# A change to a kernel

A Trainium2 kernel in raw Bass. Each change is traced through the code before it is run; then its result is given, and at the end why.

## The inputs

From the reference program:

~~~python
kernel_name = 'mk_pixart_resid_d2_seqx_r8_27b010'
~~~

The reference program's inputs, by name, type and shape:

~~~text
x: float32 [16, 128, 128]
ctx_1024: float32 [16, 128, 128]
condB_tau: float32 [16]
fside_BxS2_0: float32 [16, 128]
L0_xcond_Wq: float32 [128, 128]
L0_xcond_bq: float32 [128]
L0_xcond_Wk: float32 [128, 128]
L0_xcond_bk: float32 [128]
L0_xcond_Wv: float32 [128, 128]
L0_xcond_bv: float32 [128]
L0_xcond_Wo: float32 [128, 128]
L0_xcond_bo: float32 [128]
L0_ffn_Wg: float32 [128, 8]
L0_ffn_W1: float32 [8, 128, 512]
L0_ffn_b1: float32 [8, 512]
L0_ffn_W2: float32 [8, 512, 128]
L0_ffn_b2: float32 [8, 128]
L1_xcond_Wq: float32 [128, 128]
L1_xcond_bq: float32 [128]
L1_xcond_Wk: float32 [128, 128]
L1_xcond_bk: float32 [128]
L1_xcond_Wv: float32 [128, 128]
L1_xcond_bv: float32 [128]
L1_xcond_Wo: float32 [128, 128]
L1_xcond_bo: float32 [128]
L1_ffn_Wg: float32 [128, 8]
L1_ffn_bg: float32 [8]
L1_ffn_W1: float32 [8, 128, 512]
L1_ffn_b1: float32 [8, 512]
L1_ffn_W2: float32 [8, 512, 128]
L1_ffn_b2: float32 [8, 128]
~~~

## The kernel

This version passes the check below. Parts that the changes do not touch are left out, as marked.

~~~python
from contextlib import ExitStack
import numpy as np
import concourse.bass as bass
from concourse import mybir
F32 = mybir.dt.float32
F32R = mybir.dt.float32r
ALU = mybir.AluOpType
ACT = mybir.ActivationFunctionType
AX = mybir.AxisListType
P = 128
LAYERS = 2
BATCHES = 16
GROUP = 4
GROUPS = BATCHES // GROUP
GT = GROUP * P
TOKENS = BATCHES * P
HEADS = 16
HD = P // HEADS
HG = 4
HROWS = P // HG
UNITS = HG
EXPERTS = 8
FF = 512
FC = FF // P
LN_EPS = 1e-5
GATE_EPS = 1e-12
SOFTMAX_SCALE = 1.0 / float(np.sqrt(HD))
MISC_BANKS = 3
H_BANKS = 2
VW = 16
HW = 32
Y_BANKS = 2
ROW_ONE, ROW_MAX = 3 * HD, 3 * HD + 2
B1_ROWS = EXPERTS * FC
MISC = ("wT", "rT", "ctxT", "xT1", "qp", "kp", "vp", "qs", "ks", "mT", "pT", "oT", "wo", "xT2", "lg", "gT",
        "acc")
def attention_order(layer):
    def piece(g, *names):
        return [(n, layer, g) if isinstance(n, str) else (n[0], layer, g, n[1]) for n in names]
    if layer == 0:
        yield from piece(0, "ln1a", "ctxT", "wT", "rT", "ln1b")
    else:
        yield from piece(0, "ln1a", "ln1b")
    yield from piece(0, "xT1", "kp", "qp", *[(k, j) for k in ("ks", "qs") for j in range(HG)], "vp")
    grouped = [("ln1a", -7, 0), ("ln1b", -7, 2), ("xT1", -7, 3), ("kp", -5, 2), ("qp", -5, 3), ("vp", -3, 3)]
    grouped += [((k, j), at, j) for j in range(HG) for k, at in (("ks", -4), ("qs", -3))]
    grouped += [("ctxT", -5, 0)] if layer == 0 else []
    single = [("wT", 0, 3), ("w0", 2, 3)] if layer == 0 else []
    done = [("ln2a", 6, 0), ("ln2b", 6, 2), ("xT2", 6, 3), ("lg", 7, 2), ("lg2", 8, 0), ("lg3", 8, 1), ("gT", 8, 3)]
    for s in range(-2, BATCHES + 2):
        between = [[] for _ in range(UNITS)]
        if 2 <= s < BATCHES + 2:
            for i, name in ((0, "pT"), (2, "oT"), (3, "wo")):
                between[i].append((name, layer, s - 2))
        for g in range(GROUPS):
            for name, at, i in (grouped if g else []) + done:
                if s == max(g * GROUP + at, -2):
                    between[i] += piece(g, name)
        for name, at, i in single:
            if s == at:
                between[i].append((name, int(name == "wT"), 0))
        for i in range(UNITS):
            if s + 2 < BATCHES:
                yield ("A", layer, s + 2, i)
            if 0 <= s < BATCHES and i:
                yield ("B", layer, s, i - 1)
            if i == 2 and 0 <= s + 1 < BATCHES:
                yield ("mT", layer, s + 1)
            if 1 <= s <= BATCHES:
                yield ("PV", layer, s - 1, i)
            yield from between[i]
        if 0 <= s < BATCHES:
            yield ("B", layer, s, UNITS - 1)
ATTENTION = [list(attention_order(layer)) for layer in range(LAYERS)]
def slots_of(layer):
    last, g = EXPERTS // 2 - 1, GROUPS - 1
    slots = {(0, -1, 0): [("pT", layer, BATCHES - 1)], (0, -1, 1): [("oT", layer, BATCHES - 1)],
             (0, -1, 2): [("wo", layer, BATCHES - 1)], (0, -1, 3): [("ln2a", layer, g)]}
    for k, c, kind in ((0, 0, "ln2b"), (0, 1, "xT2"), (0, 2, "lg"), (1, 0, "lg2"), (1, 1, "lg3"), (1, 2, "gT")):
        slots[(0, k, c)] = [(kind, layer, g)]
    for k in range(GROUPS - 1):
        slots[(last, GROUPS + 1 + k, 3)] = [("acc", layer, k)]
    if layer + 1 < LAYERS:
        for k, c, kind in ((1, 0, "kp"), (1, 1, "vp"), (6, 0, "ln1a"), (6, 1, "ln1b"), (6, 2, "xT1"), (7, 0, "qp")):
            slots[(last, k, c)] = [(kind, layer + 1, 0)]
        for j in range(HG):
            slots.setdefault((last, 7, j), []).append(("ks", layer + 1, 0, j))
    return slots
SLOTS = [slots_of(layer) for layer in range(LAYERS)]
IN_SLOTS = {piece for slots in SLOTS for pieces in slots.values() for piece in pieces}
ORDER = [[piece for piece in order if piece not in IN_SLOTS] for order in ATTENTION]
SEQUENCE = []
for layer_ in range(LAYERS):
    SEQUENCE += ORDER[layer_] + [p for at in sorted(SLOTS[layer_]) for p in SLOTS[layer_][at]]
    SEQUENCE += [("acc", layer_, GROUPS - 1)]
MISC_USE = {piece: n for n, piece in enumerate(p for p in SEQUENCE if p[0] in MISC)}
def build(nc, gates_dram, x, ctx_in, tau, delta, wts, b1, bqk, bv, bo, wg, bg, w1, w2, b2, out):
    stack = ExitStack()
    with stack:
        def sb(name, shape, dt=F32):
            return stack.enter_context(nc.sbuf_tensor(name, shape, dt))
        def sem(name):
            return stack.enter_context(nc.semaphore(name))
        def f32(ap):
            return ap.bitcast(F32)
        X = sb("X", [P, BATCHES, P])
        ctx_raw = sb("ctx_raw", [P, BATCHES, P])
        ctx_hi, ctx_lo = sb("ctx_hi", [P, TOKENS], F32R), sb("ctx_lo", [P, TOKENS], F32R)
        xt_hi, xt_lo = sb("xt_hi", [P, TOKENS], F32R), sb("xt_lo", [P, TOKENS], F32R)
        w_hi, w_lo = sb("w_hi", [P, LAYERS, 4, P], F32R), sb("w_lo", [P, LAYERS, 4, P], F32R)
        cols = sb("cols", [P, P])
        B2_ROW = LAYERS * (B1_ROWS + 2)
        N_ROWS = B2_ROW + LAYERS * EXPERTS
        ident = sb("ident", [P, P])
        ident_r = sb("ident_r", [P, P], F32R)
        one_cols = sb("one_cols", [P, 2])
        sel_q_hi, sel_q_lo = sb("sel_q_hi", [P, HG, P], F32R), sb("sel_q_lo", [P, HG, P], F32R)
        sel_k_hi, sel_k_lo = sb("sel_k_hi", [P, HG, P], F32R), sb("sel_k_lo", [P, HG, P], F32R)
        tau_sc = sb("tau_sc", [P, BATCHES])
        tau_raw = sb("tau_raw", [P, BATCHES])
        k_extra = sb("k_extra", [P, TOKENS], F32R)
        bv_all, bo_all = sb("bv_all", [P, LAYERS, P]), sb("bo_all", [P, LAYERS, P])
# ... lines 123 to 134 left out
        q2 = sb("q2", [P, 2, HG, P], F32R)
        probs = sb("probs", [P, 2, UNITS, HG, P])
        w_raw, rows_raw = probs[:, 0:LAYERS, 0, :, :], probs[:, 0, 1, 0, :]
        delta_raw, delta_sc = probs[0:BATCHES, 0, 1, 1, :], probs[0:BATCHES, 0, 1, 2, :]
        delta_hi, delta_lo = probs[0:BATCHES, 1, 1, 0, :], probs[0:BATCHES, 1, 1, 1, :]
        v_sb = sb("v_sb", [P, 2, GROUP, HEADS, VW])
        heads_t = sb("heads_t", [P, HG * P])
# ... lines 142 to 150 left out
        before = cmp_ge
        rank = sb("rank", [P, GROUP, EXPERTS])
        gates = sb("gates", [P, GROUP, EXPERTS])
        gates_t = ctx_raw[0:EXPERTS, :, :].rearrange("p b d -> p (b d)")
        hidden = probs[:, 0, 0:2, :, :].rearrange("p s j l -> p s (j l)")
        gate_all = probs[:, 1, 0:2, :, :].rearrange("p s j l -> p s (j l)")
        weighted = sb("weighted", [P, 2, GT])
        def acc(g):
            return probs[:, g // 2, 2 + g % 2, :, :].rearrange("p j l -> p (j l)")
        w1_raw, w2_raw = sb("w1_raw", [P, 2, FF]), sb("w2_raw", [P, 2, FC, P])
        w1_hi, w1_lo = sb("w1_hi", [P, 2, FF], F32R), sb("w1_lo", [P, 2, FF], F32R)
        w2_hi, w2_lo = sb("w2_hi", [P, 2, FC, P], F32R), sb("w2_lo", [P, 2, FC, P], F32R)
        bank = [stack.enter_context(nc.psum_tensor(f"bank{n}", [P, 512], F32)) for n in range(8)]
        a_bank, b_bank, pv_bank, misc_bank = bank[0:2], bank[2:4], bank[4], bank[5:8]
        h_bank, y_bank = bank[0:2], bank[2:4]
        in_small = sem("in_small")
# ... lines 167 to 178 left out
        xn_ready, bo_added = sem("xn_ready"), sem("bo_added")
# ... lines 180 to 183 left out
        pv_full, pv_free, attn_ready = sem("pv_full"), sem("pv_free"), sem("attn_ready")
# ... lines 185 to 195 left out
        weighted_ready, acc_ready = sem("weighted_ready"), sem("acc_ready")
        def hidden_part(part, slot):
            return big[:, slot, part, :, :]
        def q_tile(g):
            return big[:, g % 2, 0, :, :]
        def k_tile(g):
            return big[:, g % 2, 1, :, :]
        def misc(piece):
            n = MISC_USE[piece]
            return misc_bank[n % MISC_BANKS], n
        def wait_full(eng, n):
            eng.wait_ge(misc_full, n + 1)
        def wait_done(eng, piece):
            n = MISC_USE[piece]
            eng.wait_ge(misc_done[n % MISC_BANKS], n // MISC_BANKS + 1)
        def done(n):
            return misc_done[n % MISC_BANKS]
        UPL = BATCHES * UNITS
        HPL = EXPERTS * GROUPS * FC
        YPL = EXPERTS * GROUPS
        block = stack.enter_context(nc.Block())
        @block.sync
        def _(sp):
            def load_tokens(g):
                bs = slice(g * GROUP, (g + 1) * GROUP)
                sp.dma_start(X[:, bs, :], x[bs].rearrange("b t d -> t b d")).then_inc(in_x[g], 16)
                if g:
                    sp.dma_start(ctx_raw[:, bs, :], ctx_in[bs].rearrange("b t d -> t b d")).then_inc(in_ctx[g], 16)
            def load_weights(layer):
                for k in range(4):
                    sp.dma_start(w_raw[:, layer, k, :], wts[layer][k]).then_inc(in_w[layer], 16)
# ... lines 227 to 231 left out
            def load_expert(layer, e, slot):
                sp.dma_start(w1_raw[:, slot, :], w1[layer][e]).then_inc(w_load[slot], 16)
                sp.dma_start(w2_raw[:, slot, :, :], w2[layer][e].rearrange("(c p) d -> p c d", p=P)).then_inc(w_load[slot], 16)
# ... lines 235 to 240 left out
            for layer in range(LAYERS):
                sp.dma_start(bo_all[:, layer, :], bo[layer].partition_broadcast(P)).then_inc(in_small, 16)
                sp.dma_start(bv_all[:, layer, :], bv[layer].partition_broadcast(P)).then_inc(in_small, 16)
                sp.dma_start(wg_raw[:, layer, :], wg[layer]).then_inc(in_small, 16)
            sp.dma_start(bg_all[:, :], bg.partition_broadcast(P)).then_inc(in_small, 16)
            for layer in range(LAYERS):
                for b in range(BATCHES):
# ... lines 248 to 250 left out
                    if b % GROUP == 0:
                        for j in range(HG):
                            wait_done(sp, ("ks", layer, b // GROUP, j))
                    if n >= 2:
                        sp.wait_ge(a_full, (n - 1) * UNITS)
# ... lines 256 to 266 left out
                def store_gates(g):
                    wait_done(sp, ("gT", layer, g))
                    ts = slice(g * GT, (g + 1) * GT)
                    sp.dma_start(gates_dram[layer][:, ts], gates_t[:, ts]).then_inc(gates_out, 16)
                def spread_gates(it, slot, g):
                    u = slot * GROUPS + g
                    sp.wait_ge(y_free, it * (2 * GROUPS) + (layer * YPL + u + 1))
                    sp.dma_start(gate_all[:, u % 2, :],
                                 gates_dram[layer][it * 2 + slot, g * GT:(g + 1) * GT].partition_broadcast(P))\
                      .then_inc(gate_all_ready[u % 2], 16)
                def expert_pair(it):
                    for slot in range(2):
                        for g in range(GROUPS):
                            if isinstance(it, int) and it == 0 and slot == 0:
                                if g == GROUPS - 1:
                                    store_gates(g)
                                sp.wait_ge(gates_out, 16 * (layer * GROUPS + max(g + 1, GROUPS - 1)))
                            if g == 0:
                                last = isinstance(it, int) and it == EXPERTS // 2 - 1
                                if not last or layer + 1 < LAYERS:
                                    sp.wait_ge(w2_ready, it * 2 + (layer * EXPERTS + slot + 1))
                                    if last:
                                        load_expert(layer + 1, slot, slot)
                                    else:
                                        load_expert(layer, it * 2 + (2 + slot), slot)
                            spread_gates(it, slot, g)
                sp.wait_ge(pv_full, (layer + 1) * BATCHES)
                for g in range(GROUPS - 1):
                    store_gates(g)
# ... lines 296 to 299 left out
            for g in range(GROUPS):
                wait_done(sp, ("acc", LAYERS - 1, g))
                bs = slice(g * GROUP, (g + 1) * GROUP)
                sp.dma_start(out[bs].rearrange("b t d -> t b d"), X[:, bs, :]).then_inc(out_done, 16)
            sp.wait_ge(out_done, 16 * GROUPS)
        @block.gpsimd
        def _(pool):
# ... lines 307 to 310 left out
                               base=0, pattern=[[-1, P]], channel_multiplier=1).then_inc(ident_ready, 1)
            pool.memset(minus_half[:, :], -0.5)
            for sel in (sel_q_hi, sel_q_lo, sel_k_hi, sel_k_lo):
                pool.memset(f32(sel[:, :, :]), 0.0).then_inc(const_ready, 1)
            pool.memset(f32(k_extra[:, :]), 0.0).then_inc(const_ready, 1)
            def late_constants():
                pool.memset(lower[:, :, :], 1.0).then_inc(pool_step, 1)
                pool.wait_ge(pool_step, 2)
                pool.affine_select(out=lower[:, :, :], in_=lower[:, :, :], compare_op=ALU.is_gt, fill=0.0, base=0,
                                   pattern=[[1, EXPERTS], [-1, EXPERTS]], channel_multiplier=0).then_inc(const_ready, 1)
                pool.memset(f32(max_cols[:, :, :]), 0.0).then_inc(const_ready, 1)
                pool.memset(f32(k_apart[:, :, :, :, :]), 0.0).then_inc(const_ready, 1)
            steps = [2]
            def chained(ins):
                steps[0] += 1
                ins.then_inc(pool_step, 1)
                pool.wait_ge(pool_step, steps[0])
            def run(piece):
                layer = piece[1]
                kind, g = piece[0], piece[2]
                if kind in ("ln1a", "ln2a"):
                    if LN_INDEX[piece] == 0:
                        pool.wait_ge(const_ready, ZERO_EXTRA)
                    pool.wait_ge(var_ready, LN_INDEX[piece] + 1)
                    pool.tensor_tensor(rstd[:, :], var_eps[:, :], minus_half[:, :], ALU.pow).then_inc(rstd_ready, 1)
                    if LN_INDEX[piece] == 0:
                        late_constants()
                if kind == ("vp" if layer == 0 and g == 0 else "ln1b"):
                    pool.wait_ge(xn_ready, LN_INDEX[("ln1a", layer, g)] + 1)
                    if g == 0 and layer == 0:
                        pool.wait_ge(in_small, 16 * N_SMALL)
                    bs = slice(g * GROUP, (g + 1) * GROUP)
                    pool.tensor_tensor(X[:, bs, :], X[:, bs, :],
                                       bo_all[:, layer, :].unsqueeze(1).broadcast_to([P, GROUP, P]),
                                       ALU.add).then_inc(bo_added, 1)
                if kind == "lg":
                    pool.wait_ge(compared, layer * GROUPS + g + 1)
                    for t in range(GROUP):
                        ins = pool.tensor_tensor(cmp_low[:, t, :, :], cmp_ge[:, t, :, :], lower[:, :, :], ALU.mult)
                    chained(ins)
                    for t in range(GROUP):
                        ins = pool.tensor_tensor(before[:, t, :, :], lower[:, :, :].rearrange("p a c -> p c a"),
                                                 cmp_low[:, t, :, :].rearrange("p a c -> p c a"), ALU.subtract)
                    chained(ins)
                    pool.tensor_tensor(before[:, :, :, :], before[:, :, :, :], cmp_low[:, :, :, :],
                                       ALU.add).then_inc(before_ready, 1)
                if kind in ("kp", "qp"):
                    k = int(kind == "qp")
                    n = SPLIT_INDEX[piece]
                    if n >= 2:
                        last = ("qs" if k else "ks", *SPLITS[n - 2][1:], HG - 1)
                        wait_full(pool, MISC_USE[last])
                    pool.wait_ge(part_hi_ready, n + 1)
                    pool.tensor_tensor(part_lo[:, k, :], full[:, k, :], f32(part_hi[:, k, :]),
                                       ALU.subtract).then_inc(part_lo_ready, 1)
            def slot_pieces(it, k, c):
                if isinstance(it, int):
                    for piece in SLOTS[layer].get((it, k, c), ()):
                        run(piece)
            for layer in range(LAYERS):
                for piece in ORDER[layer]:
                    run(piece)
                pairs, per = EXPERTS // 2, 2 * GROUPS
                if layer:
                    wait_full(pool, MISC_USE[("acc", layer - 1, GROUPS - 1)])
                def split_odd(it, slot, g, c):
                    u = slot * GROUPS + g
                    pool.wait_ge(hh_ready, it * (per * FC) + (layer * HPL + u * FC + c + 1))
                    pool.tensor_tensor(hidden_part(1, u % 2)[:, c, :], hidden[:, c % 2, :],
                                       f32(hidden_part(0, u % 2)[:, c, :]), ALU.subtract).then_inc(pl_ready, 1)
                def accumulate(it, slot, g):
                    u = slot * GROUPS + g
                    pool.wait_ge(y_free, it * per + (layer * YPL + u + 1 + Y_BANKS))
                    pool.wait_ge(acc_ready, it * per + (layer * (YPL + 1) + u + 1))
                    pool.tensor_tensor(acc(g), acc(g), weighted[:, u % 2, :], ALU.add).then_inc(acc_ready, 1)
                def expert_pair(it):
                    units = [(it, slot, g) for slot in range(2) for g in range(GROUPS)]
                    follow = units[1:] + ([] if isinstance(it, int) and it == EXPERTS // 2 - 1 else [(it + 1, 0, 0)])
                    for k, unit in enumerate(units):
                        for c in range(FC):
                            if k < len(follow) and c % 2:
                                split_odd(*follow[k], c)
                            slot_pieces(it, k, c)
                        accumulate(*unit)
                for c in range(FC):
                    if c % 2:
                        split_odd(0, 0, 0, c)
                    slot_pieces(0, -1, c)
                pool.wait_ge(pv_full, (layer + 1) * BATCHES)
                pool.memset(probs[:, :, 2:4, :, :], 0.0).then_inc(acc_ready, 1)
                expert_pair(0)
                with pool.Fori(1, pairs - 1) as it:
                    expert_pair(it)
                expert_pair(pairs - 1)
        @block.tensor
        def _(pe):
            def claim(piece):
                b, n = misc(piece)
                if n >= MISC_BANKS:
                    pe.wait_ge(misc_done[n % MISC_BANKS], n // MISC_BANKS)
                return b
            def product(dst, hi, lo, rhi, rlo):
                pe.matmul(dst, hi, rhi, start=True, stop=False)
                pe.matmul(dst, hi, rlo, start=False, stop=False)
                return pe.matmul(dst, lo, rhi, start=False, stop=True)
            def tokens(b):
                return slice(b * P, (b + 1) * P)
            pe.wait_ge(ident_ready, 1)
            def run(piece):
                layer = piece[1]
                kind = piece[0]
                g = b = piece[2]
                grp = slice(g * GT, (g + 1) * GT)
                if kind == "wT":
                    pe.wait_ge(in_w[layer], 16 * 4)
                    dst = claim(piece)
                    for k in range(4):
                        last = pe.transpose(dst[:, k * P:(k + 1) * P], w_raw[:, layer, k, :], ident[:, :])
                    last.then_inc(misc_full, 1)
                elif kind == "rT":
                    pe.wait_ge(in_rows, 16 * 4 * LAYERS)
                    dst = claim(piece)
                    pe.transpose(dst[:, 0:N_ROWS], rows_raw[0:N_ROWS, :], ident[0:N_ROWS, 0:N_ROWS]).then_inc(misc_full, 1)
                elif kind == "ctxT":
                    pe.wait_ge(in_ctx[g], 16)
                    dst = claim(piece)
                    for t in range(GROUP):
                        last = pe.transpose(dst[:, tokens(t)], ctx_raw[:, g * GROUP + t, :], ident[:, :])
                    last.then_inc(misc_full, 1)
                elif kind in ("xT1", "xT2"):
                    pe.wait_ge(xn_ready, LN_INDEX[("ln" + kind[2] + "a", layer, g)] + 1)
                    dst = claim(piece)
                    for t in range(GROUP):
                        last = pe.transpose(dst[:, tokens(t)], xn[:, t, :], ident[:, :])
                    last.then_inc(misc_full, 1)
                elif kind == "kp":
                    wait_done(pe, ("wT", layer, 0))
                    wait_done(pe, ("ctxT", 0, g))
                    dst = claim(piece)
                    product(dst[:, :], w_hi[:, layer, 1, :], w_lo[:, layer, 1, :],
                            ctx_hi[:, grp], ctx_lo[:, grp]).then_inc(misc_full, 1)
                elif kind == "qp":
                    wait_done(pe, ("xT1", layer, g))
                    dst = claim(piece)
                    product(dst[:, :], w_hi[:, layer, 0, :], w_lo[:, layer, 0, :],
                            xt_hi[:, grp], xt_lo[:, grp]).then_inc(misc_full, 1)
                elif kind == "vp":
                    dst = claim(piece)
                    for t in range(GROUP):
# ... lines 460 to 463 left out
                elif kind in ("qs", "ks"):
                    j = piece[3]
                    k = int(kind == "qs")
                    if j == 0:
                        pe.wait_ge(part_lo_ready, SPLIT_INDEX[("qp" if k else "kp", layer, g)] + 1)
                        pe.wait_ge(sel_ready, 1)
                    dst = claim(piece)
# ... lines 471 to 478 left out
                elif kind == "A":
# ... lines 480 to 482 left out
                    if b % GROUP == 0 and i == 0:
                        for j in range(HG):
                            wait_done(pe, ("qs", layer, grp_, j))
                    if n >= 2:
                        pe.wait_ge(a_free, n - 1)
# ... lines 488 to 515 left out
                elif kind == "PV":
# ... lines 517 to 519 left out
                    if i == 0:
                        if b == 0 and layer == 0:
                            pe.wait_ge(sel_ready, 2)
                        if b % GROUP == 0:
                            wait_done(pe, ("vp", layer, b // GROUP))
                        pe.wait_ge(pv_free, layer * BATCHES + b)
                    for j in range(HG):
# ... lines 527 to 529 left out
                    if i == UNITS - 1:
                        last.then_inc(pv_full, 1)
                elif kind == "pT":
                    pe.wait_ge(pv_free, layer * BATCHES + b + 1)
# ... lines 534 to 546 left out
                elif kind == "lg":
                    wait_done(pe, ("xT2", layer, g))
                    dst = claim(piece)
                    for t in range(GROUP):
# ... lines 551 to 554 left out
                elif kind == "gT":
# ... lines 556 to 559 left out
                    last.then_inc(misc_full, 1)
                elif kind == "acc":
                    pe.wait_ge(acc_ready, (layer + 1) * (YPL + 1) - GROUPS + g + 1)
                    dst = claim(piece)
                    for t in range(GROUP):
                        last = pe.transpose(dst[:, tokens(t)], acc(g)[:, tokens(t)], ident[:, :])
                    last.then_inc(misc_full, 1)
            def slot_pieces(it, k, c):
                if isinstance(it, int):
                    for piece in SLOTS[layer].get((it, k, c), ()):
                        run(piece)
            for layer in range(LAYERS):
                if layer > 0:
                    pe.wait_ge(h_free, layer * HPL + H_BANKS)
                    pe.wait_ge(y_free, layer * YPL + Y_BANKS)
                for piece in ORDER[layer]:
                    run(piece)
                pe.wait_ge(a_free, (layer + 1) * UPL)
                pe.wait_ge(b_free, (layer + 1) * UPL)
                def hidden_chunk(it, slot, g, c):
                    n = (slot * GROUPS + g) * FC + c
                    if g == 0 and c == 0:
                        pe.wait_ge(w1_ready, it * 2 + (layer * EXPERTS + slot + 1))
                    pe.wait_ge(h_free, it * (2 * GROUPS * FC) + (layer * HPL + n + 1))
                    dst = h_bank[c % H_BANKS][:, :]
                    cs, ts = slice(c * P, (c + 1) * P), slice(g * GT, (g + 1) * GT)
                    product(dst, w1_hi[:, slot, cs], w1_lo[:, slot, cs], xt_hi[:, ts], xt_lo[:, ts]).then_inc(h_full, 1)
                def output_part(it, slot, g, c):
                    u = slot * GROUPS + g
                    if g == 0 and c == 0:
                        pe.wait_ge(w2_ready, it * 2 + (layer * EXPERTS + slot + 1))
                    if c == 0:
                        pe.wait_ge(y_free, it * (2 * GROUPS) + (layer * YPL + u + 1))
                    ready = (hl_ready, pl_ready)[c % 2]
                    pe.wait_ge(ready, it * (GROUPS * FC) + (layer * HPL // 2 + (u * FC + c) // 2 + 2))
                    dst = y_bank[u % 2][:, :]
                    hi, lo = hidden_part(0, u % 2)[:, c, :], hidden_part(1, u % 2)[:, c, :]
                    pe.matmul(dst, w2_hi[:, slot, c, :], hi, start=(c == 0), stop=False)
                    pe.matmul(dst, w2_lo[:, slot, c, :], hi, start=False, stop=False)
                    last = pe.matmul(dst, w2_hi[:, slot, c, :], lo, start=False, stop=(c == FC - 1))
                    if c == FC - 1:
                        last.then_inc(y_full, 1)
                def expert_pair(it):
                    units = [(it, slot, g) for slot in range(2) for g in range(GROUPS)]
                    follow = units[1:] + ([] if isinstance(it, int) and it == EXPERTS // 2 - 1 else [(it + 1, 0, 0)])
                    for k, unit in enumerate(units):
                        for c in range(FC):
                            if k < len(follow):
                                hidden_chunk(*follow[k], c)
                            output_part(*unit, c)
                            slot_pieces(it, k, c)
                for c in range(FC):
                    hidden_chunk(0, 0, 0, c)
                    slot_pieces(0, -1, c)
                expert_pair(0)
                with pe.Fori(1, EXPERTS // 2 - 1) as it:
                    expert_pair(it)
                expert_pair(EXPERTS // 2 - 1)
                run(("acc", layer, GROUPS - 1))
        @block.scalar
        def _(act):
            act.sem_inc(h_free, H_BANKS)
            act.dma_start(ctx_raw[:, 0:GROUP, :], ctx_in[0:GROUP].rearrange("b t d -> t b d")).then_inc(in_ctx[0], 16)
            for layer in range(LAYERS):
                act.dma_start(rows_raw[layer * B1_ROWS:(layer + 1) * B1_ROWS, :],
                              b1[layer].rearrange("e (c p) -> (e c) p", p=P)).then_inc(in_rows, 16)
                for k in range(2):
                    r = LAYERS * B1_ROWS + 2 * layer + k
                    act.dma_start(rows_raw[r:r + 1, :], bqk[layer][k].rearrange("(a n) -> a n", a=1)).then_inc(in_rows, 16)
                r = B2_ROW + layer * EXPERTS
                act.dma_start(rows_raw[r:r + EXPERTS, :], b2[layer]).then_inc(in_rows, 16)
            hi_target = {"wT": lambda p: w_hi[:, p[1], :, :].rearrange("p k n -> p (k n)"),
                         "ctxT": lambda p: ctx_hi[:, p[2] * GT:(p[2] + 1) * GT],
                         "xT1": lambda p: xt_hi[:, p[2] * GT:(p[2] + 1) * GT],
                         "xT2": lambda p: xt_hi[:, p[2] * GT:(p[2] + 1) * GT],
                         "oT": lambda p: attn_hi[:, p[2] % 2, :]}
            def hi_part(piece):
                src, n = misc(piece)
                wait_full(act, n)
                dst = hi_target[piece[0]](piece)
                act.activation(dst, src[:, 0:dst.shape[1]], ACT.Copy).then_inc(hi_ready, 1)
            def split_weights(k, slot):
                raw, hi = ((w1_raw, w1_hi), (w2_raw, w2_hi))[k]
                src, dst = raw[:, slot], hi[:, slot]
                if k:
                    src, dst = (a.rearrange("p c d -> p (c d)") for a in (src, dst))
                act.activation(dst, src, ACT.Copy).then_inc(w_hi_ready, 1)
            def run(piece):
                layer = piece[1]
                kind = piece[0]
# ... lines 650 to 652 left out
                elif kind == "rT":
                    src, n = misc(piece)
                    wait_full(act, n)
                    act.activation(cols[:, 0:N_ROWS], src[:, 0:N_ROWS], ACT.Copy).then_inc(done(n), 1)
                elif kind == "w0":
                    act.wait_ge(w_load[0], 32)
                    for k in range(2):
                        split_weights(k, 0)
                elif kind in ("kp", "qp"):
                    k = int(kind == "qp")
                    n = SPLIT_INDEX[piece]
                    if n >= 2:
                        wait_full(act, MISC_USE[("qs" if k else "ks", *SPLITS[n - 2][1:], HG - 1)])
                    act.wait_ge(full_ready, n + 1)
                    act.activation(part_hi[:, k, :], full[:, k, :], ACT.Copy).then_inc(part_hi_ready, 1)
                elif kind == "ks":
                    src, n = misc(piece)
                    wait_full(act, n)
                    if g == 0 and piece[3] == 0:
                        act.wait_ge(sel_ready, 1)
                    act.activation(k_tile(g)[:, piece[3], :], src[:, :], ACT.Identity,
                                   bias=one_cols[:, 1:2]).then_inc(done(n), 1)
                elif kind == "mT":
                    src, n = misc(piece)
                    wait_full(act, n)
                    act.activation(q2[:, b % 2, :, :].rearrange("p j l -> p (j l)"), src[:, :],
                                   ACT.Copy).then_inc(done(n), 1)
                elif kind == "qs":
                    src, n = misc(piece)
# ... lines 682 to 684 left out
                    act.activation(q_tile(g)[:, piece[3], :], src[:, :], ACT.Identity,
                                   bias=one_cols[:, 0:1]).then_inc(done(n), 1)
                elif kind == "B":
                    i = piece[3]
                    n = layer * UPL + b * UNITS + i
                    act.wait_ge(b_full, n + 1)
                    if i == 0 and layer * BATCHES + b >= 2:
                        act.wait_ge(pv_full, layer * BATCHES + b - 1)
                    act.activation(probs[:, b % 2, i, :, :].rearrange("p j l -> p (j l)"), b_bank[n % 2][:, :],
                                   ACT.Exp).then_inc(b_free, 1)
                elif kind == "PV" and piece[3] == UNITS - 1:
                    act.wait_ge(pv_full, layer * BATCHES + b + 1)
                    if layer * BATCHES + b >= 1:
                        lb = layer * BATCHES + b - 1
# ... lines 699 to 703 left out
                elif kind == "gT":
                    src, n = misc(piece)
                    wait_full(act, n)
                    act.activation(gates_t[:, g * GT:(g + 1) * GT], src[0:EXPERTS, :], ACT.Copy).then_inc(done(n), 1)
            def slot_pieces(it, k, c):
                if isinstance(it, int):
                    for piece in SLOTS[layer].get((it, k, c), ()):
                        run(piece)
# ... lines 712 to 715 left out
                def expert_pair(it):
                    per = 2 * GROUPS
                    last_pair = isinstance(it, int) and it == EXPERTS // 2 - 1
                    for slot in range(2):
                        for g in range(GROUPS):
                            u = slot * GROUPS + g
                            if g >= 2 and not (slot and last_pair and layer + 1 == LAYERS):
                                loads = (layer * EXPERTS // 2 + slot + 1) * 32
                                act.wait_ge(w_load[1 - slot], it * 32 + loads)
                                act.wait_ge(y_full, it * per + (layer * YPL + slot * GROUPS + 1))
                                split_weights(g - 2, 1 - slot)
                            for c in range(FC):
                                n = u * FC + c
                                act.wait_ge(h_full, it * (per * FC) + (layer * HPL + n + 1))
                                act.wait_ge((hl_ready, pl_ready)[c % 2],
                                            it * (per * FC // 2) + ((layer * HPL + n) // 2 + 1))
                                act.sem_inc(act_step, 1)
                                col = it * (2 * FC) + (layer * B1_ROWS + slot * FC + c)
                                act.activation(hidden[:, c % 2, :], h_bank[c % H_BANKS][:, :], func,
                                               bias=cols[:, bass.ds(col, 1)]).then_inc(h_free, 1)
                                slot_pieces(it, u - 1, c)
                    if last_pair:
                        for c in range(FC):
                            slot_pieces(it, per - 1, c)
# ... lines 740 to 744 left out
        def _(dve):
            steps = [0]
            def chained(ins):
                steps[0] += 1
                ins.then_inc(dve_step, 1)
                dve.wait_ge(dve_step, steps[0])
# ... lines 751 to 758 left out
            def lo_part(piece):
                src, n = misc(piece)
                hi, lo = split_target[piece[0]](piece)
                hi_count[0] += 1
                dve.wait_ge(hi_ready, hi_count[0])
                dve.tensor_tensor(lo, src[:, 0:hi.shape[1]], f32(hi), ALU.subtract).then_inc(done(n), 1)
            def scores_constants():
                dve.wait_ge(in_delta, 16 * 2)
# ... lines 767 to 782 left out
            def other_constants():
                dve.memset(v_sb[:, :, :, :, :], 0.0).then_inc(dve_step, 1)
                steps[0] += 1
                dve.wait_ge(in_small, 16 * N_SMALL)
                chained(dve.tensor_copy(wg_hi[:, :, :], wg_raw[:, :, :]))
                dve.tensor_tensor(wg_lo[:, :, :], wg_raw[:, :, :], f32(wg_hi[:, :, :]), ALU.subtract)
                dve.memset(v_sb[:, :, :, :, HD:HD + 1], 1.0)
                dve.memset(pv_bank[:, :], 0.0).then_inc(sel_ready, 1)
                dve.wait_ge(const_ready, N_CONST)
            def split_weights(k, slot):
                raw, hi, lo, ready = ((w1_raw, w1_hi, w1_lo, w1_ready), (w2_raw, w2_hi, w2_lo, w2_ready))[k]
                dve.tensor_tensor(lo[:, slot], raw[:, slot], f32(hi[:, slot]), ALU.subtract).then_inc(ready, 1)
            top, total, rtotal, picked, guarded, rpicked = (gsmall[:, k, :] for k in range(6))
            def over_experts(a):
                return a.unsqueeze(2).broadcast_to([P, GROUP, EXPERTS])
            by_head = max_cols[:, :, :].rearrange("p j (i r) -> p i j r", r=HROWS)
            def run(piece):
                layer = piece[1]
                kind = piece[0]
                g = b = piece[2]
                bs = slice(g * GROUP, (g + 1) * GROUP)
                if kind in ("ln1a", "ln2a"):
                    if kind == "ln1a":
                        if layer:
                            wait_done(dve, ("acc", layer - 1, g))
                        else:
                            dve.wait_ge(in_x[g], 16)
# ... lines 810 to 853 left out
                elif kind == "vp":
# ... lines 855 to 858 left out
                    for t in range(GROUP):
                        ins = dve.tensor_tensor(
                            v_sb[:, g % 2, t, :, 0:HD], src[:, t * P:(t + 1) * P].rearrange("p (h e) -> p h e", e=HD),
                            bv_all[:, layer, :].rearrange("p (h e) -> p h e", e=HD), ALU.add)
                    ins.then_inc(done(n), 1)
                elif kind == "A":
                    i = piece[3]
                    n = layer * UPL + b * UNITS + i
                    dve.wait_ge(a_full, n + 1)
                    dve.tensor_reduce(neg_max[:, b % 2, i * HG:(i + 1) * HG],
                                      a_bank[n % 2][:, :].rearrange("p (j s) -> p j s", s=P),
                                      AX.X, ALU.max, negate=True).then_inc(a_free, 1)
                    if i == UNITS - 1:
                        dve.wait_ge(a_free, n + 1)
# ... lines 873 to 879 left out
                elif kind == "pT":
# ... lines 881 to 884 left out
                    dve.tensor_tensor(attn[:, :].rearrange("p (h e) -> p h e", e=HD), pv[:, :, 0:HD],
                                      rec[:, :].unsqueeze(2).broadcast_to([P, HEADS, HD]), ALU.mult)\
                        .then_inc(done(n), 1)
                elif kind == "wo":
                    src, n = misc(piece)
                    wait_full(dve, n)
                    if b % GROUP == 0:
                        dve.wait_ge(bo_added, layer * GROUPS + b // GROUP + 1)
                    dve.tensor_tensor(X[:, b, :], src[:, 0:P], X[:, b, :], ALU.add).then_inc(done(n), 1)
                    if b % GROUP == GROUP - 1:
                        wait_done(dve, piece)
                elif kind == "lg":
# ... lines 897 to 902 left out
                    else:
                        ins = dve.tensor_copy(logits[:, :, :], logit_src)
                    ins.then_inc(done(n), 1)
                    wait_done(dve, piece)
                    chained(dve.tensor_reduce(top, logits[:, :, :], AX.X, ALU.max))
# ... lines 908 to 913 left out
                elif kind == "lg2":
# ... lines 915 to 925 left out
                    chained(dve.scalar_tensor_tensor(out=numer[:, :, :], in0=rank[:, :, :], scalar=1.5,
                                                     in1=weight[:, :, :], op0=ALU.is_lt, op1=ALU.mult))
                elif kind == "lg3":
                    chained(dve.tensor_reduce(picked, numer[:, :, :], AX.X, ALU.add))
                    chained(dve.tensor_scalar(guarded, picked, GATE_EPS, None, ALU.max))
                    chained(dve.reciprocal(rpicked, guarded))
                    dve.tensor_tensor(gates[:, :, :], numer[:, :, :], over_experts(rpicked), ALU.mult)\
                       .then_inc(gates_ready, 1)
                elif kind == "acc":
                    src, n = misc(piece)
                    wait_full(dve, n)
                    dve.tensor_tensor(X[:, bs, :], src[:, :].rearrange("p (b d) -> p b d", d=P), X[:, bs, :],
                                      ALU.add).then_inc(done(n), 1)
                    wait_done(dve, piece)
            def slot_pieces(it, k, c):
                if isinstance(it, int):
                    for piece in SLOTS[layer].get((it, k, c), ()):
                        run(piece)
            for layer in range(LAYERS):
                for piece in ORDER[layer]:
                    run(piece)
                per = 2 * GROUPS
                def split_hidden(it, slot, g, c):
                    u = slot * GROUPS + g
                    n = layer * HPL + u * FC + c
                    dve.wait_ge(h_free, it * (per * FC) + (n + 1 + H_BANKS))
                    dve.tensor_copy(hidden_part(0, u % 2)[:, c, :], hidden[:, c % 2, :]).then_inc(hh_ready, 1)
                    if c % 2 == 0:
                        dve.wait_ge(hh_ready, it * (per * FC) + (n + 1))
                        dve.tensor_tensor(hidden_part(1, u % 2)[:, c, :], hidden[:, c % 2, :],
                                          f32(hidden_part(0, u % 2)[:, c, :]), ALU.subtract).then_inc(hl_ready, 1)
                def weigh_output(it, slot, g):
                    u = slot * GROUPS + g
                    dve.wait_ge(y_full, it * per + (layer * YPL + u + 1))
                    dve.wait_ge(gate_all_ready[u % 2], it * (16 * GROUPS) + 16 * (layer * YPL // 2 + u // 2 + 1))
                    dve.wait_ge(acc_ready, it * per + (layer * (YPL + 1) + u + 0))
                    column = cols[:, bass.ds(it * 2 + (B2_ROW + layer * EXPERTS + slot), 1)]
                    dve.scalar_tensor_tensor(out=weighted[:, u % 2, :], in0=y_bank[u % 2][:, :], scalar=column,
                                             in1=gate_all[:, u % 2, :], op0=ALU.add, op1=ALU.mult).then_inc(y_free, 1)
                def expert_pair(it):
                    units = [(it, slot, g) for slot in range(2) for g in range(GROUPS)]
                    follow = units[1:] + ([] if isinstance(it, int) and it == EXPERTS // 2 - 1 else [(it + 1, 0, 0)])
                    for k, unit in enumerate(units):
                        for c in range(FC):
                            if k < len(follow):
                                split_hidden(*follow[k], c)
                            slot_pieces(it, k, c)
                        weigh_output(*unit)
                        if k % GROUPS in (1, 2) and not (k >= GROUPS and len(follow) < len(units) and layer + 1 == LAYERS):
                            matrix, ahead = k % GROUPS - 1, k // GROUPS
                            dve.wait_ge(w_hi_ready, it * 4 + (layer * 2 * EXPERTS + 3 + 2 * ahead + matrix))
                            split_weights(matrix, 1 - ahead)
                for c in range(FC):
                    split_hidden(0, 0, 0, c)
                    slot_pieces(0, -1, c)
                expert_pair(0)
                with dve.Fori(1, EXPERTS // 2 - 1) as it:
                    expert_pair(it)
                expert_pair(EXPERTS // 2 - 1)
                run(("acc", layer, GROUPS - 1))
LNS = [p for p in SEQUENCE if p[0] in ("ln1a", "ln2a")]
LN_INDEX = {p: n for n, p in enumerate(LNS)}
SPLITS = [p for p in SEQUENCE if p[0] in ("kp", "qp")]
SPLIT_INDEX = {p: n for n, p in enumerate(SPLITS)}
N_SMALL = 3 * LAYERS + 1
ZERO_SEL = 4
ZERO_EXTRA = ZERO_SEL + 1
N_CONST = ZERO_EXTRA + 3
def kernel(**inputs):
    import concourse.bacc as bacc
    from concourse.bass_utils import run_bass_kernel_spmd
    nc = bacc.Bacc("TRN2", target_bir_lowering=False, num_devices=1)
    arrays, aps = {}, {}
    for name, value in inputs.items():
        a = np.ascontiguousarray(value)
        arrays[f"in_{name}"] = a
        aps[name] = nc.dram_tensor(f"in_{name}", a.shape, mybir.dt.from_np(a.dtype), kind="ExternalInput").ap()
    out = nc.dram_tensor("out_x", (BATCHES, P, P), F32, kind="ExternalOutput").ap()
    def both(part, names):
        return [[aps[f"L{layer}_{part}_{n}"] for n in names] for layer in range(LAYERS)]
    def each(name):
        return [aps[f"L{layer}_{name}"] for layer in range(LAYERS)]
    gates_dram = [nc.dram_tensor(f"gates{layer}", (EXPERTS, TOKENS), F32).ap() for layer in range(LAYERS)]
    build(nc, gates_dram, aps["x"], aps["ctx_1024"], aps["condB_tau"], aps["fside_BxS2_0"],
          both("xcond", ("Wq", "Wk", "Wv", "Wo")), each("ffn_b1"), both("xcond", ("bq", "bk")),
          each("xcond_bv"), each("xcond_bo"), each("ffn_Wg"), aps["L1_ffn_bg"], each("ffn_W1"), each("ffn_W2"),
          each("ffn_b2"), out)
# ... lines 1013 to 1015 left out
~~~

## The check

Each version is built for the chip and then run in the instruction-level simulator with its race detector on. The run must end, and the outputs must be finite and agree with the reference within bounds. A version can fail by a data race, a semaphore race, a deadlock, NaN or inf, wrong values, a read of memory that it has not written, or a refusal by the build. The simulator fills memory that was never written with NaN and refuses most reads of bytes that still belong to an earlier tile. The race detector takes semaphore waits and drains, with what follows from them, as order. Queue order serves between TensorE's matmuls and transposes, except in the row-tile case below; on another engine it does not order a compute instruction's write after an earlier compute instruction's read, whatever the distance. It also counts as data races, when nothing orders them, two engines on one PSUM bank and 32-partition quadrant, reads included; two matmuls from different row tiles of one tiling mode into one bank and quadrant; and two Pool instructions in which different Q7 cores both read or both write the same 16 partitions, the cores being counted from each operand's start partition. A wait on an engine's compute instruction covers its earlier compute instructions. Most reads of SBUF or PSUM bytes last written under another tensor's name are refused, padding included.

## Change 1, to the kernel above

~~~diff
--- before.py
+++ after.py
@@ -41,11 +41,19 @@
         yield from piece(0, "ln1a", "ctxT", "wT", "rT", "ln1b")
     else:
         yield from piece(0, "ln1a", "ln1b")
-    yield from piece(0, "xT1", "kp", "qp", *[(k, j) for k in ("ks", "qs") for j in range(HG)], "vp")
-    grouped = [("ln1a", -7, 0), ("ln1b", -7, 2), ("xT1", -7, 3), ("kp", -5, 2), ("qp", -5, 3), ("vp", -3, 3)]
+    yield from piece(0, "xT1", "kp", "qp")
+    yield from piece(1, "ln1a")
+    yield from piece(0, *[(k, j) for k in ("ks", "qs") for j in range(HG)])
+    yield from piece(1, "ln1b")
+    grouped = [("ln1a", -7, 0), ("ln1b", -7, 2), ("bo", -7, 2), ("xT1", -7, 3), ("kp", -5, 2), ("qp", -5, 3), ("vp", -3, 3)]
     grouped += [((k, j), at, j) for j in range(HG) for k, at in (("ks", -4), ("qs", -3))]
     grouped += [("ctxT", -5, 0)] if layer == 0 else []
-    single = [("wT", 0, 3), ("w0", 2, 3)] if layer == 0 else []
+    second = [("xT1", -2, 0), ("kp", -2, 3), ("qp", -1, 0), ("vp", 1, 3)]
+    second += [(("ks", j), at, i) for j, (at, i) in enumerate(((-1, 1), (-1, 3), (0, 0), (0, 1)))]
+    second += [(("qs", j), at, i) for j, (at, i) in enumerate(((0, 2), (0, 3), (1, 0), (1, 1)))]
+    second += [("ctxT", -2, 2)] if layer == 0 else []
+    singles = [(-2, 1, ("vp", layer, 0)), (-2, 2, ("bo", layer, 0)), (-1, 0, ("bo", layer, 1))]
+    singles += [(0, 3, ("wT", 1, 0)), (2, 3, ("w0", 0, 0))] if layer == 0 else [(-1, 2, ("acc", layer - 1, GROUPS - 1))]
     done = [("ln2a", 6, 0), ("ln2b", 6, 2), ("xT2", 6, 3), ("lg", 7, 2), ("lg2", 8, 0), ("lg3", 8, 1), ("gT", 8, 3)]
     for s in range(-2, BATCHES + 2):
         between = [[] for _ in range(UNITS)]
@@ -53,12 +61,15 @@
             for i, name in ((0, "pT"), (2, "oT"), (3, "wo")):
                 between[i].append((name, layer, s - 2))
         for g in range(GROUPS):
-            for name, at, i in (grouped if g else []) + done:
-                if s == max(g * GROUP + at, -2):
+            for name, at, i in (grouped if g > 1 else []) + done:
+                if s == g * GROUP + at:
                     between[i] += piece(g, name)
-        for name, at, i in single:
+        for name, at, i in second:
             if s == at:
-                between[i].append((name, int(name == "wT"), 0))
+                between[i] += piece(1, name)
+        for at, i, single in singles:
+            if s == at:
+                between[i].append(single)
         for i in range(UNITS):
             if s + 2 < BATCHES:
                 yield ("A", layer, s + 2, i)
@@ -76,12 +87,12 @@
     last, g = EXPERTS // 2 - 1, GROUPS - 1
     slots = {(0, -1, 0): [("pT", layer, BATCHES - 1)], (0, -1, 1): [("oT", layer, BATCHES - 1)],
              (0, -1, 2): [("wo", layer, BATCHES - 1)], (0, -1, 3): [("ln2a", layer, g)]}
-    for k, c, kind in ((0, 0, "ln2b"), (0, 1, "xT2"), (0, 2, "lg"), (1, 0, "lg2"), (1, 1, "lg3"), (1, 2, "gT")):
+    for k, c, kind in ((0, 1, "ln2b"), (0, 3, "xT2"), (1, 0, "lg"), (1, 1, "lg2"), (1, 2, "lg3"), (1, 3, "gT")):
         slots[(0, k, c)] = [(kind, layer, g)]
     for k in range(GROUPS - 1):
         slots[(last, GROUPS + 1 + k, 3)] = [("acc", layer, k)]
     if layer + 1 < LAYERS:
-        for k, c, kind in ((1, 0, "kp"), (1, 1, "vp"), (6, 0, "ln1a"), (6, 1, "ln1b"), (6, 2, "xT1"), (7, 0, "qp")):
+        for k, c, kind in ((1, 0, "kp"), (1, 1, "vp"), (6, 0, "ln1a"), (6, 2, "ln1b"), (7, 0, "xT1"), (7, 1, "qp")):
             slots[(last, k, c)] = [(kind, layer + 1, 0)]
         for j in range(HG):
             slots.setdefault((last, 7, j), []).append(("ks", layer + 1, 0, j))
@@ -92,7 +103,7 @@
 SEQUENCE = []
 for layer_ in range(LAYERS):
     SEQUENCE += ORDER[layer_] + [p for at in sorted(SLOTS[layer_]) for p in SLOTS[layer_][at]]
-    SEQUENCE += [("acc", layer_, GROUPS - 1)]
+SEQUENCE += [("acc", LAYERS - 1, GROUPS - 1)]
 MISC_USE = {piece: n for n, piece in enumerate(p for p in SEQUENCE if p[0] in MISC)}
 def build(nc, gates_dram, x, ctx_in, tau, delta, wts, b1, bqk, bv, bo, wg, bg, w1, w2, b2, out):
     stack = ExitStack()
@@ -335,7 +346,7 @@
                     pool.tensor_tensor(rstd[:, :], var_eps[:, :], minus_half[:, :], ALU.pow).then_inc(rstd_ready, 1)
                     if LN_INDEX[piece] == 0:
                         late_constants()
-                if kind == ("vp" if layer == 0 and g == 0 else "ln1b"):
+                if kind == "bo":
                     pool.wait_ge(xn_ready, LN_INDEX[("ln1a", layer, g)] + 1)
                     if g == 0 and layer == 0:
                         pool.wait_ge(in_small, 16 * N_SMALL)
@@ -392,12 +403,12 @@
                                 split_odd(*follow[k], c)
                             slot_pieces(it, k, c)
                         accumulate(*unit)
+                pool.wait_ge(pv_full, (layer + 1) * BATCHES)
+                pool.memset(probs[:, :, 2:4, :, :], 0.0).then_inc(acc_ready, 1)
                 for c in range(FC):
                     if c % 2:
                         split_odd(0, 0, 0, c)
                     slot_pieces(0, -1, c)
-                pool.wait_ge(pv_full, (layer + 1) * BATCHES)
-                pool.memset(probs[:, :, 2:4, :, :], 0.0).then_inc(acc_ready, 1)
                 expert_pair(0)
                 with pool.Fori(1, pairs - 1) as it:
                     expert_pair(it)
@@ -615,7 +626,8 @@
                 with pe.Fori(1, EXPERTS // 2 - 1) as it:
                     expert_pair(it)
                 expert_pair(EXPERTS // 2 - 1)
-                run(("acc", layer, GROUPS - 1))
+                if layer + 1 == LAYERS:
+                    run(("acc", layer, GROUPS - 1))
         @block.scalar
         def _(act):
             act.sem_inc(h_free, H_BANKS)
@@ -982,7 +994,8 @@
                 with dve.Fori(1, EXPERTS // 2 - 1) as it:
                     expert_pair(it)
                 expert_pair(EXPERTS // 2 - 1)
-                run(("acc", layer, GROUPS - 1))
+                if layer + 1 == LAYERS:
+                    run(("acc", layer, GROUPS - 1))
 LNS = [p for p in SEQUENCE if p[0] in ("ln1a", "ln2a")]
 LN_INDEX = {p: n for n, p in enumerate(LNS)}
 SPLITS = [p for p in SEQUENCE if p[0] in ("kp", "qp")]
~~~

### Trace

1. Hunks in order.
 - `attention_order` preamble: `ln1a(1)` goes between `qp(0)` and the `ks`/`qs` of group 0, and `ln1b(1)` follows them. `vp(0)` leaves the preamble. `bo` becomes a piece.
 - New tables `second` (group 1) and `singles` (`vp(0)`, `bo`, `wT`, `w0`, and in layer 1 `acc(0,3)`). `grouped` now serves g > 1 without the clamp.
 - `slots_of`: tail pieces of group 3 move to (0,1),(0,3),(1,0)..(1,3). Next-layer `ln1b`, `xT1`, `qp` move to (6,2),(7,0),(7,1).
 - `SEQUENCE`: the trailing `acc` is added once, for the last layer only.
 - Pool: X += bo runs on `bo`. The memset of `probs[:, :, 2:4]` moves ahead of the prologue.
 - PE and DVE: the trailing `run(("acc", ...))` runs only in the last layer.

2. Is every piece still produced once? Group 2: ln1a at s=1, kp and qp 3, ks 4, qs 5, vp 5. Group 3: 5, 7, 8, 9, 9. All are at least -2, so dropping `max` loses nothing. For `done` with g=3, ln2a would be s=18, outside -2..17, and slots supply it. Group 1: xT1 (-2,0), ctxT (-2,2), kp (-2,3), qp (-1,0), ks (-1,1),(-1,3),(0,0),(0,1), qs (0,2),(0,3),(1,0),(1,1), vp (1,3). In layer 1, `vp(1,0)` is in `IN_SLOTS`, so `ORDER` filters it. `("acc",0,3)` is in no slot (k runs 0..2), so it stays in `ORDER[1]` once.

3. Does any engine choke on `bo`? It is absent from `MISC`, so it takes no bank number. The printed PE, ACT and DVE chains match by kind and have no catching `else`. Pool matches `if kind == "bo"`.

4. Does `bo_added` keep its order? `bo` runs at (-2,2), (-1,0), s=1, s=5 in each layer, so the increments arrive as g = 0..3. `wo` waits `bo_added >= layer*GROUPS + b//GROUP + 1`, first at s=2 for b=0 and at s=6 for b=4. The X write waits `xn_ready >= LN_INDEX + 1`, the same wait that PE's transpose of xn takes, so the LN reads of X are finished. The `in_small` wait sits on bo(0,0), the first one.

5. Can `vp(0)` be late for constants? Partly left out: run, scores_constants and the head of DVE's `vp`. `other_constants` has the wait `const_ready >= N_CONST`. If it hangs on `vp(0)`, its first dependents are `by_head`/`max_cols` at A(0,3) in s=-2, and `vp(0)` stands at unit 1 of that s. PE's PV for b=0 is at s=1 and waits `sel_ready >= 2` and `vp` done. Pool's `late_constants` follow its first piece and depend on nothing later. No cycle shows.

6. `ln1a(1)` early: are xn, var and rstd free? DVE order is ln1b(0), xT1(0), kp, qp, ln1a(1). xT1's `lo_part` waits `hi_ready`, which ACT raises only after the transpose of xn that waited `xn_ready`, so the earlier DVE reads and the PE read are both covered. In layer 1 the slots give ln1a(0) (6,0), ln1b(0) (6,2), xT1(0) (7,0), and only then `ORDER[1]` starts with ln1a(1). It needs acc(0,1) done, which is slot (6,3). ln1a(1,3) at s=5 needs acc(0,3), at s=-1. In layer 0, ln1a(1) waits `in_x[1]`; PE, ACT and Pool finish `ks` of group 0 without it, apart from `sel_ready`, whose call site is unseen.

7. Split parity. `SPLITS[n-2]` must be of the same kind. The order is kp0, qp0, kp1, qp1, kp2, qp2, kp3, qp3, then kp(1,0) at (3,1,0) and qp(1,0) at (3,7,1), then kp(1,1). It alternates. n=2 waits for ks(0,0,3), n=3 for qs(0,0,3), both in the preamble. kp(1,1) waits for ks(1,0,3), slot (7,3). All are earlier in PE order.

8. Slot 7 contents: (7,0)=[xT1, ks0], (7,1)=[qp, ks1], (7,2)=[ks2], (7,3)=[acc2, ks3]. PE's ks1 claims the bank of xT1, three uses back, released by DVE `lo_part` at (7,0). PE's qp waits xT1 done, also (7,0). ACT reaches k=7 slots in its final `last_pair` loop, after chunk (7,3), whose matmul PE issued at k=6. Nothing waits forward. xt_hi group 0 was last read by unit 4's chunks, issued at k=3.

9. Tail slots: does unit 3 read xt group 3 before it is split? PE issues `hidden_chunk` of unit 3 at k=2. xT2 is at (0,3), and `lg` at (1,0) does `wait_done(pe, ("xT2", ...))` before k=2. DVE's lo part at (0,3) precedes weigh 0. gT at (1,3): SP's `store_gates(3)` comes after spreads 0, 1, 2, which need `gates_out >= 48` in layer 0 and `y_free` up to 3, met by weigh 0. Weigh 1 needs only spread 1, and weigh 3 is later than gT, so no cycle. ACT at u=2, c=3 waits for gT; PE reaches it after output_part(1,3), whose `pl_ready` comes from Pool at k=0. Pool's `lg` at (1,0) follows accumulate(0), which needs weigh 0, already before k=1 on DVE.

10. Early Pool memset: `pv_full >= (layer+1)*16` is met by PV of b=15 at s=16, inside ORDER, so Pool cannot block on its own prologue. The bytes i=2,3 were read by PV and written by ACT's Exp before that. In layer 1 the memset also follows the transpose of acc(3), at s=-1. `acc_ready` goes 33 to 34 there; weigh u=0 waits for 33, and accumulate(0) for 34. Counts unchanged.

11. The deferred `acc(0,3)` at (-1,2) of layer 1. PE waits `acc_ready >= (0+1)*33 - 4 + 3 + 1 = 33`, that is one memset plus 32 accumulates. The last accumulate waits `y_free >= 24+7+1+2 = 34` = 2+32, reached by weigh 7. Who overwrites acc(3) = `probs[:,1,3]`? ACT's B(1,1,3), at s=1, after a `b_full` from PE issued after the transpose; matmuls complete in program order according to the Trainium skill's TensorE page. B(1,0,·) at s=0 touches `probs[:,0]`, whose acc(0), acc(1) were transposed in slots. hidden and gate_all are free once PE passed `h_free` and `y_free >= 34`. Pool's `wait_full` for acc(0,3) now names a smaller number, already produced. DVE's X write touches group 3, while bo(1,3) is at s=5.

12. `big` slot 1: ks(1,1,0) at s=-1 has ACT write `big[:,1,1]`, last used as hidden_part of unit 7. ACT waits `misc_full` of that ks, raised after all expert matmuls; the DVE and Pool reads of hidden_part(0) ended before `hl_ready`/`pl_ready`, which PE waited for. q_tile(1) likewise. v_sb slot 1: vp(1,1) at s=1 writes after a later PE matmul than layer 0's PV 15.

13. Weighing: no printed line gives a fault. The riskiest new access is PE's late read of acc(3) in `probs` while layer 1's attention has begun; it is closed by `acc_ready >= 33` before it and by the `b_full` wait ahead of B(1,1,3). The remaining doubt is in unseen DVE and SP lines tied to the moved `vp(0)` and `ln1a(1)`. The forecast is a pass.

Verdict before the run: it passes the check (chance of passing: 86 in 100).

### Result

The version passed the check.

## Why change 1 passed

A near version failed with a data race:

~~~text
RaceCondition: Single-core race (core 0)
READ(bo_all) without proper synchronization with prior op WRITE(bo_all) that updates in_small to 16, but this READ only waited on in_small >= 0. The prior op is SDMA packets on HWDGE queue of SP (qSPDynamicHW) engines 0,1,2,3,4,5,6,7,8,9,10,11,12,13,14,15 (#17 on engine 0).
Prior Instruction I-71 :  SP DMACopy out=[dt.float32@bo_all_set:[[256, 128], [1, 128]]] in=[dt.float32@in_L0_xcond_bo_set:[[0, 128], [1, 128]]] queue=qSPDynamicHW mode=Copy oob_is_err=True cce_op=AluOpType.bypass single_packet=False ant_dge_precooked=True  update:S[in_small]+=16
[cut]
~~~

From that version to this one:

~~~diff
--- before.py
+++ after.py
@@ -46,5 +46,5 @@
     yield from piece(0, *[(k, j) for k in ("ks", "qs") for j in range(HG)])
     yield from piece(1, "ln1b")
-    grouped = [("ln1a", -7, 0), ("ln1b", -7, 2), ("xT1", -7, 3), ("kp", -5, 2), ("qp", -5, 3), ("vp", -3, 3)]
+    grouped = [("ln1a", -7, 0), ("ln1b", -7, 2), ("bo", -7, 2), ("xT1", -7, 3), ("kp", -5, 2), ("qp", -5, 3), ("vp", -3, 3)]
     grouped += [((k, j), at, j) for j in range(HG) for k, at in (("ks", -4), ("qs", -3))]
     grouped += [("ctxT", -5, 0)] if layer == 0 else []
@@ -53,5 +53,5 @@
     second += [(("qs", j), at, i) for j, (at, i) in enumerate(((0, 2), (0, 3), (1, 0), (1, 1)))]
     second += [("ctxT", -2, 2)] if layer == 0 else []
-    singles = [(-2, 1, ("vp", layer, 0))]
+    singles = [(-2, 1, ("vp", layer, 0)), (-2, 2, ("bo", layer, 0)), (-1, 0, ("bo", layer, 1))]
     singles += [(0, 3, ("wT", 1, 0)), (2, 3, ("w0", 0, 0))] if layer == 0 else [(-1, 2, ("acc", layer - 1, GROUPS - 1))]
     done = [("ln2a", 6, 0), ("ln2b", 6, 2), ("xT2", 6, 3), ("lg", 7, 2), ("lg2", 8, 0), ("lg3", 8, 1), ("gT", 8, 3)]
@@ -347,5 +347,5 @@
                     if LN_INDEX[piece] == 0:
                         late_constants()
-                if kind == ("vp" if layer == 0 and g == 0 else "ln1b"):
+                if kind == "bo":
                     pool.wait_ge(xn_ready, LN_INDEX[("ln1a", layer, g)] + 1)
                     if g == 0 and layer == 0:
~~~

The add of `bo` was the easiest thing to break. Pool reads `bo_all`, which SP loads by DMA, and its only printed guard is `if g == 0 and layer == 0: pool.wait_ge(in_small, 16 * N_SMALL)`. That guard covers later groups only if group 0's add comes first on Pool.

In the near version the add ran under `kind == ("vp" if layer == 0 and g == 0 else "ln1b")`. Its preamble already held `ln1b` of group 1, while `vp` of group 0 had moved to (-2, 1). Group 1's add therefore came first and skipped the wait. The message shows this: a read of `bo_all` that "only waited on in_small >= 0" against the SP DMA.

Here `if kind == "bo"` separates the add from `ln1b`, and `singles` puts group 0 at (-2, 2) before group 1 at (-1, 0). The full `in_small` count of 16 × 7 = 112 is thus awaited first. In the kernel before the change, `vp` of group 0 stood in the preamble, ahead of group 1's `ln1b` in s = -2.

The deciding rule is in the message and the Trainium skill's DMA page: data has landed only once the full completion count has been awaited. On a chip the near version could add a stale bias; not run.

The trace in hindsight. The forecast was right. Step 4 decided it: "The `in_small` wait sits on bo(0,0), the first one", with `bo` order g = 0, 1, 2, 3. Step 11 has one false phrase: `wait_full` for acc(0,3) "now names a smaller number". The number grew, because the misc pieces of `ORDER[1]` before (-1, 2) now precede it in `SEQUENCE`; the wait still holds, since PE transposes acc(0,3) in `ORDER[1]`. Its waits of 33 and 34 recount correctly. Step 5, and the `sel_ready` remark in step 6, rested on left-out lines; the pass settles both for the simulator only. Step 13 ranked the late read of acc(3) as riskiest, though the near version broke at the `bo_all` read.

To carry over. When a reordering moves pieces in a shared issue order, find each one-time wait guarded by a first-index condition such as `g == 0 and layer == 0`, and check that this piece still precedes every other reader of the same DMA-loaded buffer on that engine.
